# A change to a kernel

A Trainium2 kernel in raw Bass. Each change is traced through the code before it is run; then its result is given, and at the end why.

## The inputs

From the reference program:

~~~python
kernel_name = 'mk_decoder_postln_d1_seqx_r8_d9b96c'
~~~

The reference program's inputs, by name, type and shape:

~~~text
x: float32 [1, 1024, 128]
ctx_1024: float32 [1, 6404, 128]
L0_attn_U: float32 [128, 32]
L0_xattn_Wq: float32 [128, 128]
L0_xattn_bq: float32 [128]
L0_xattn_Wk: float32 [128, 128]
L0_xattn_bk: float32 [128]
L0_xattn_Wv: float32 [128, 128]
L0_xattn_bv: float32 [128]
L0_xattn_Wo: float32 [128, 128]
L0_xattn_bo: float32 [128]
L0_ffn_clip_x: float32 [1]
L0_ffn_clip_down: float32 [1]
L0_ffn_w_gate: float32 [352, 128]
L0_ffn_w_up: float32 [352, 128]
L0_ffn_w_down: float32 [128, 352]
~~~

## The kernel

This version passes the check below. Parts that the changes do not touch are left out, as marked.

~~~python
from contextlib import ExitStack
import concourse.bass as bass
from concourse import mybir
F32 = mybir.dt.float32
BF16 = mybir.dt.bfloat16
I32 = mybir.dt.int32
ALU = mybir.AluOpType
ACT = mybir.ActivationFunctionType
AX = mybir.AxisListType
P = 128
D = 128
R = 32
T = 1024
TQ = T // P
HQ = 512
S = 6404
NT = -(-S // P)
LAST = S - (NT - 1) * P
CT = 3
NC = NT // CT
CK = CT * P
H = 16
DH = D // H
G = 4
NG = H // G
KR = 96
BU = 3
BPC = CT * G // BU
NP = 4
AHEAD = 3
PHASES = NG * (T // HQ)
LAST_UNITS = (CT - 1) * G + 1
LAST_BPC = LAST_UNITS // BU
BPP = (NC - 1) * BPC + LAST_BPC
HALF = NG * BPP
BLOCKS = PHASES * BPP
I = 352
IT = -(-I // P)
ISPANS = [(P, 0, 2), (I - 2 * P, 2, 3)]
EPS = 1e-5
QMAX = 127.0
ROUND = 1.5 * 2.0 ** 23
SCORE_LIMIT = 60.0
SCALE = float(DH) ** -0.5
assert NT == NC * CT and BPC == NP and NC % 4 == 1 and LAST <= P // G
assert LAST_UNITS % BU == 0 and HALF % NP == 0 and BLOCKS % (2 * NP) == 0
def decoder_layer(nc, x, ctx_in, U, Wq, bq, Wk, bk, Wv, bv, Wo, bo, clip_x, clip_down,
                  w_gate, w_up, w_down, out, score_limit=SCORE_LIMIT):
    stack = ExitStack()
    with stack:
        def sb(name, shape, dt=F32):
            return stack.enter_context(nc.sbuf_tensor(name, shape, dt))
        def sem(name):
            return stack.enter_context(nc.semaphore(name))
        k_parts_dram = nc.dram_tensor("k_parts_dram", [NC, 3, P, CK], BF16, kind="Internal")
        q_parts_dram = nc.dram_tensor("q_parts_dram", [2, 3, P, HQ], BF16, kind="Internal")
        shift_dram = nc.dram_tensor("shift_dram", [2, NG, 3, G, HQ], BF16, kind="Internal")
        ps = stack.enter_context(nc.psum_tensor("ps", [P, 8, 512], F32))
        ACC = [6, 7]
# ... lines 60 to 95 left out
        x2 = sb("x2", [P, TQ, D])
        ctx_nat = sb("ctx_nat", [P, 4, CT, D])
        ctx_t = sb("ctx_t", [P, 2, CK])
        kf = sb("kf", [P, 2, CK])
# ... lines 100 to 113 left out
        v_op = sb("v_op", [P, 2, CT, G * (DH + 1)])
        probs = sb("probs", [P, NP, BU, 512])
# ... lines 116 to 162 left out
        k_loaded = [sem("k_loaded0"), sem("k_loaded1")]
        q_loaded = [sem("q_loaded0"), sem("q_loaded1")]
        v_staged = sem("v_staged")
        scores_done, probs_ready, values_done = sem("scores_done"), sem("probs_ready"), sem("values_done")
# ... lines 167 to 173 left out
            def __init__(self, engine, semaphore):
                self.engine, self.semaphore, self.count = engine, semaphore, 0
            def step(self, instruction):
                self.count += 1
                instruction.then_inc(self.semaphore, 1)
                self.engine.wait_ge(self.semaphore, self.count)
# ... lines 180 to 183 left out
        def row_bc(ap):
            v = ap.rearrange("(a n) -> a n", a=1)
            return bass.AP(v.tensor, v.offset, [[0, P], [1, ap.shape[0]]])
        block = stack.enter_context(nc.Block())
        def load_k(sp, slot, chunk, group, signal, counter, count):
            src = k_parts_dram[chunk, 0, group, :].rearrange("(d k) t -> d (k t)", k=G)
            offsets = [sp.snap(src.offset + a * (P * CK)) for a in range(3)]
            sp.wait_ge(counter, count)
            for a in range(3):
                sp.dma_start(k_op[32 * a:32 * a + 24, slot, :, :].rearrange("p k t -> p (k t)"),
                             bass.AP(src.tensor, offsets[a], [[0, 3]] + [list(v) for v in src.ap])
                             ).then_inc(signal, 16)
        def load_q(sp, slot, half, group_rows, group, signal, counter=None, count=None):
            src = q_parts_dram[half, 0, group_rows, :].rearrange("(d k) t -> d (k t)", k=G)
            src = bass.AP(src.tensor, sp.snap(src.offset), [[P * HQ, 3]] + [list(v) for v in src.ap])
            if counter is not None:
                sp.wait_ge(counter, count)
            for a in range(3):
                sp.dma_start(q_op[32 * a:32 * a + 24, slot, :, :].rearrange("p k t -> p (k t)"),
                             src).then_inc(signal, 16)
            sp.dma_start(q_op[24:27, slot, :, :].rearrange("p k t -> p (k t)"),
                         shift_dram[half, group].rearrange("j k t -> j (k t)")).then_inc(signal, 16)
        def general_shift_sp(sp):
            with sp.Fori(0, 2) as half:
# ... lines 208 to 219 left out
        def general_shift_dve(dve):
            with dve.Fori(0, 2 * NG) as n:
                dve.memset(row_max[:], -3.0e38).then_inc(g_max_taken, 1)
                with dve.Fori(0, NC) as c:
                    for k in range(G):
                        dve.wait_ge(g_scores_done, n * (NC * G) + c * G + (k + 2))
                        dve.wait_ge(g_max_taken, n * (2 * NC * G + 1) + c * (2 * G) + (2 * k + 1))
                        dve.tensor_reduce(chunk_max[:, :, k], ps[:, 0:4, 0:CK], AX.X, ALU.max
                                          ).then_inc(g_max_taken, 1)
                        dve.wait_ge(g_max_taken, n * (2 * NC * G + 1) + c * (2 * G) + (2 * k + 2))
                        dve.tensor_tensor(row_max[:, :, k], row_max[:, :, k], chunk_max[:, :, k],
                                          ALU.max).then_inc(g_max_taken, 1)
                dve.wait_ge(g_turned, n + 2)
                dve.tensor_scalar(shift_f[:, 0, :], ps[0:16, 4, 0:P], -1.0, None, ALU.mult
                                  ).then_inc(g_shift_step, 1)
                dve.wait_ge(g_shift_step, 5 * n + 1)
                dve.tensor_copy(shift_parts[:, 0, :], shift_f[:, 0, :]).then_inc(g_shift_step, 1)
                dve.wait_ge(g_shift_step, 5 * n + 2)
                dve.tensor_tensor(shift_f[:, 1, :], shift_f[:, 0, :], shift_parts[:, 0, :],
                                  ALU.subtract).then_inc(g_shift_step, 1)
                dve.wait_ge(g_shift_step, 5 * n + 3)
                dve.tensor_copy(shift_parts[:, 1, :], shift_f[:, 1, :]).then_inc(g_shift_step, 1)
                dve.wait_ge(g_shift_step, 5 * n + 4)
                dve.tensor_tensor(shift_parts[:, 2, :], shift_f[:, 1, :], shift_parts[:, 1, :],
                                  ALU.subtract).then_inc(g_shift_step, 1)
                dve.wait_ge(shift_written, 48 * n + 48)
# ... lines 246 to 262 left out
        def _(sp):
            sp.dma_start(x_nat[:], x_rows).then_inc(x_loaded, 16)
            def load_ctx(c0, k):
                sp.dma_start(ctx_nat[:, k % 4], ctx_rows[:, bass.ds((c0 + k) * CT, CT), :]
                             ).then_inc(ctx_loaded[k % 4], 16)
            def store_k(c0, k):
                sp.wait_ge(k_parts_ready, c0 + (k + 1))
                sp.dma_start(k_parts_dram[c0 + k].rearrange("a p t -> p a t"), k_parts[:, k % 4]
                             ).then_inc(k_parts_written[k % 4], 16)
# ... lines 272 to 283 left out
            sp.dma_start(w_dn[:], w_down).then_inc(ffn_w_loaded, 16)
            for j, clip in enumerate((clip_x, clip_down)):
                sp.dma_start(clips[:, j:j + 1], row_bc(clip)).then_inc(ffn_w_loaded, 16)
            sp.dma_start(wo_sb[:], Wo).then_inc(wo_loaded, 16)
# ... lines 288 to 295 left out
            sp.wait_ge(ctx_turned, last - 3)
            sp.dma_start(ctx_nat[:, 0, 0:CT - 1], ctx_rows[:, last * CT:last * CT + CT - 1, :]
                         ).then_inc(ctx_loaded[0], 16)
            tail = ctx_flat[S - P // G:S, :]
            sp.dma_start(ctx_nat[:, 0, CT - 1],
                         bass.AP(tail.tensor, tail.offset, [[0, G]] + [list(v) for v in tail.ap])
                         ).then_inc(ctx_loaded[0], 16)
# ... lines 303 to 313 left out
            for a in range(3):
                src = k_parts_dram[0, a, 0:32, :].rearrange("(d k) t -> d (k t)", k=G)
                sp.dma_start(k_op[32 * a:32 * a + 24, 0, :, :].rearrange("p k t -> p (k t)"),
                             bass.AP(src.tensor, src.offset, [[0, 3]] + [list(v) for v in src.ap])
                             ).then_inc(k_loaded[0], 16)
            for c in range(NC - 5, NC - 2):
                store_k(c - c % 4, c % 4)
# ... lines 321 to 323 left out
            for c in range(NC - 2, NC):
                store_k(c - c % 4, c % 4)
            for slot in range(4):
                sp.wait_ge(k_parts_written[slot], 16 * len(range(slot, NC, 4)))
            sp.wait_ge(flag_ready, 1)
            with sp.If(sp.value_load(flag[0:1, 0:1]) > 0):
                general_shift_sp(sp)
                sp.wait_ge(shift_written, 48 * 2 * NG)
                load_q(sp, 0, 0, slice(0, 32), 0, g_q_loaded, g_turned, 2 * NG + 1)
            with sp.Fori(0, 2) as half:
                for ph in range(NG):
                    f0 = half * HALF + ph * BPP
                    even = ph % 2
                    def load(slot, before, chunk, group):
                        load_k(sp, slot, chunk, slice(32 * group, 32 * group + 32), k_loaded[slot],
                               scores_done, before + (AHEAD + 2))
                    with sp.Fori(0, NC // 2) as r:
                        load(1 - even, f0 + r * (2 * BPC), r * 2 + 1, ph)
                        load(even, f0 + r * (2 * BPC) + BPC, r * 2 + 2, ph)
                    if ph < NG - 1:
                        load_q(sp, 1 - even, half, slice(32 * ph + 32, 32 * ph + 64), ph + 1,
                               q_loaded[1 - even])
                    else:
                        with sp.If(half < 1):
                            load_q(sp, 1 - even, 1, slice(0, 32), 0, q_loaded[1 - even])
                    load(1 - even, f0 + (NC - 1) * BPC, 0, (ph + 1) % NG)
            sp.wait_ge(k_loaded[0], 48 * (4 * NC + 1))
            sp.wait_ge(dve_tail, TAIL_OUT)
            sp.dma_start(out_rows, res[:]).then_inc(out_written, 16)
            sp.wait_ge(out_written, 16)
        @block.gpsimd
        def _(pool):
            chain = Chain(pool, pool_step)
# ... lines 357 to 368 left out
            for w, turned in ((wk_sb, wk_turned), (wq_sb, wq_turned), (bias_rows, bias_turned)):
                pool.wait_ge(w_loaded, W_LOADS)
                pool.tensor_copy(turned[:].rearrange("p (g d k) -> p g d k", g=NG, k=G),
                                 w[:].rearrange("p (g k d) -> p g d k", g=NG, k=G)
                                 ).then_inc(w_turned, 1)
            def third_part(c0, k):
                pool.wait_ge(k_mid_ready, c0 + (k + 1))
                pool.tensor_tensor(k_parts[:, k % 4, 2, :], kr[:, k % 4, :], k_parts[:, k % 4, 1, :],
                                   ALU.subtract).then_inc(k_parts_ready, 1)
            for k in range(4):
                third_part(0, k)
            chain.step(pool.affine_select(out=last_rows[:], in_=last_rows[:], compare_op=ALU.is_ge,
                                          fill=0.0, base=LAST - P // G, pattern=[[-(P // G), G]],
                                          channel_multiplier=1))
            chain.step(pool.affine_select(out=last_rows[:], in_=last_rows[:], compare_op=ALU.is_ge,
                                          fill=0.0, base=P // G - 1, pattern=[[P // G, G]],
                                          channel_multiplier=-1))
            pool.memset(zeros_bf[:], 0.0)
            pool.memset(v_all[:, :, :, DH:DH + 1], 1.0)
            chain.step(pool.memset(k_op[:], 1.0))
            pool.memset(q_op[:], 0.0).then_inc(consts_ready, 1)
            pool.tensor_copy(ident_bf[:], ident[:])
            pool.memset(ones_row[:], 1.0)
            pool.memset(ones_sq[:], 1.0)
            pool.memset(v_op[:, 1], 1.0)
            pool.memset(probs[:, 2:4], 1.0).then_inc(probs_ready, 2)
            for k in range(4):
                third_part(4, k)
            with pool.Fori(2, NC // 4) as r:
                for k in range(4):
                    third_part(r * 4, k)
            third_part(NC - 1, 0)
            pool.wait_ge(wo_loaded, 32)
            pool.wait_ge(dve_setup, V_X1)
            pool.tensor_tensor(
                x1_bo[:], x1[:],
                bass.AP(bo_bc[:].tensor, bo_bc[:].offset, [list(bo_bc[:].ap[0]), [0, TQ], [1, D]]),
                ALU.add).then_inc(x1_bo_ready, 1)
        @block.scalar
        def _(act):
            chain = Chain(act, act_step)
# ... lines 410 to 417 left out
            act.activation(y_sq[:], y_rhs[0:R, :], ACT.Square).then_inc(act_setup, 1)
            def turn_ctx(c0, k, first):
                act.wait_ge(ctx_turned, c0 + (k + 1))
                if not (first and k < 2):
                    act.wait_ge(v_projected, c0 + (k - 1))
                act.activation(ctx_t[:, k % 2, :], ps[:, k % 2, 0:CK], ACT.Copy).then_inc(ctx_t_ready, 1)
            def whole(c0, k, first):
                act.wait_ge(k_projected, c0 + (k + 1))
                if not (first and k < 2):
                    act.wait_ge(k_r_ready, c0 + (k - 1))
                act.activation(kf[:, k % 2, :], ps[:, 2 + k % 2, 0:CK], ACT.Identity,
                               bias=bias_cols[:, 0:1]).then_inc(kf_ready, 1)
            def first_part(c0, k, first):
                if not first:
                    act.wait_ge(k_parts_written[k % 4], c0 * 4 + 16 * (k // 4))
                act.wait_ge(kf_ready, c0 + (k + 1))
                act.activation(k_parts[:, k % 4, 0, :], kf[:, k % 2, :], ACT.Copy
                               ).then_inc(k_hi_ready, 1)
            def second_part(c0, k):
                act.wait_ge(k_r_ready, c0 + (k + 1))
                act.activation(k_parts[:, k % 4, 1, :], kr[:, k % 4, :], ACT.Copy
                               ).then_inc(k_mid_ready, 1)
            def prepare(c0, k, first, fresh):
                if not fresh or k >= 1:
                    if first and k == 1:
                        act.wait_ge(dve_setup, V_BIAS)
                    whole(c0, k - 1, first)
                turn_ctx(c0, k, first)
                if not fresh or k >= 1:
                    first_part(c0, k - 1, first)
                if not fresh or k >= 3:
                    second_part(c0, k - 3)
# ... lines 450 to 465 left out
            act.activation(o_t[:], ps[:, 4:6, :], ACT.Copy).then_inc(act_setup, 1)
            prepare(4, 0, False, True)
            prepare(4, 1, False, True)
            act.wait_ge(dve_setup, V_VAR)
            act.activation(rstd[:], mean_var[:, :, 1], ACT.Sqrt, bias=eps_col[:]).then_inc(act_setup, 1)
            prepare(4, 2, False, True)
            act.wait_ge(pe_setup, SETUP_X1T)
            act.activation(x_t[:], ps[:, 6:8, :], ACT.Copy).then_inc(act_setup, 1)
            prepare(4, 3, False, True)
            for half in range(2):
                act.wait_ge(pe_setup, SETUP_Q + half)
                chain.step(act.activation(qf[:, half, :], ps[:, 6 + half, :], ACT.Identity,
                                          bias=bias_cols[:, 1:2]))
                act.activation(q_parts[:, half, 0, :], qf[:, half, :], ACT.Copy).then_inc(act_setup, 1)
            with act.Fori(2, NC // 4) as r:
                for k in range(4):
                    prepare(r * 4, k, False, False)
            prepare(NC - 1, 0, False, False)
            whole(NC - 1, 0, False)
            second_part(NC - 1, -2)
            first_part(NC - 1, 0, False)
            second_part(NC - 1, -1)
            second_part(NC - 1, 0)
            act.preload_act_table(ACT.Exp)
            act.wait_ge(k_parts_ready, NC)
            with act.Fori(0, BLOCKS // (2 * NP)) as r:
                for s in range(2 * NP):
                    act.wait_ge(scores_done, r * (2 * NP) + (s + 3 + AHEAD))
                    act.activation(probs[:, s % NP], ps[:, 3 * (s % 2):3 * (s % 2) + 3, :], ACT.Exp,
                                   scale=SCALE).then_inc(probs_ready, 1)
            act.wait_ge(pe_tail, TAIL_ATT_T)
            act.activation(o_t[:], ps[:, 0:2, :], ACT.Copy).then_inc(act_tail, 1)
            act.wait_ge(dve_tail, TAIL_VAR2)
            act.activation(rstd[:], mean_var[:, :, 1], ACT.Sqrt, bias=eps_col[:]).then_inc(act_tail, 1)
            for rows, a, b in ISPANS:
                for i in range(a, b):
                    act.wait_ge(pe_tail, TAIL_GU + i)
                    act.wait_ge(dve_tail, TAIL_XQ)
                    bank = 4 * (i % 2)
                    act.activation(silu[0:rows, i, :], ps[0:rows, bank:bank + 2, :], ACT.Silu,
                                   scale=gu_s[0:rows, 0, i:i + 1]).then_inc(act_tail, 1)
            act.wait_ge(dve_tail, TAIL_VAR3)
            act.activation(rstd[:], mean_var[:, :, 1], ACT.Sqrt, bias=eps_col[:]).then_inc(act_tail, 1)
        def moments(dve, chain, source):
            for j in range(TQ - 1):
                dve.bn_stats(stats[:, j, :], source[:, j, :])
            chain.step(dve.bn_stats(stats[:, TQ - 1, :], source[:, TQ - 1, :]))
            for j in range(TQ - 1):
                dve.bn_aggr(mean_var[:, j, :], stats[:, j, :])
            return dve.bn_aggr(mean_var[:, TQ - 1, :], stats[:, TQ - 1, :])
        def normalise(dve, chain, target, source):
            chain.step(dve.reciprocal(rstd[:], rstd[:]))
            for j in range(TQ):
                last = dve.tensor_scalar(target[:, j, :], source[:, j, :], mean_var[:, j, 0:1],
                                         rstd[:, j:j + 1], ALU.subtract, ALU.mult)
            return last
        @block.vector
        def _(dve):
            chain = Chain(dve, dve_step)
# ... lines 525 to 533 left out
            dve.memset(att_rden[:], 1.0).then_inc(acc_free, 1)
            def split(c0, k, first):
                kk = k % 2
                dve.wait_ge(v_projected, c0 + (k + 1))
                dve.tensor_tensor(
                    v_all[:, bass.ds((c0 + k) * CT, CT), :, 0:DH],
                    ps[:, 4 + kk, 0:CK].rearrange("p (j h d) -> p j h d", j=CT, d=DH),
                    bass.AP(bv_bc[:].tensor, bv_bc[:].offset,
                            [list(bv_bc[:].ap[0]), [0, CT], [DH, H], [1, DH]]),
                    ALU.add).then_inc(v_ready, 1)
                dve.wait_ge(k_hi_ready, c0 + (k + 1))
                if not first:
                    dve.wait_ge(k_parts_ready, c0 + (k - 3))
                dve.tensor_reduce(k_abs[:, bass.ds(c0 + k, 1)], kf[:, kk, :], AX.X, ALU.max,
# ... lines 548 to 560 left out
            def ffn_weights():
# ... lines 562 to 567 left out
                for rows, a, b in ISPANS:
                    dve.tensor_scalar(w_gu_scale[0:rows, :, a:b], w_gu_max[0:rows, :, a:b], 1.0 / QMAX,
                                      None, ALU.mult)
                chain.step(dve.tensor_scalar(w_dn_s[:, 1:2], w_dn_s[:, 0:1], 1.0 / QMAX, None, ALU.mult))
                for rows, a, b in ISPANS:
                    dve.reciprocal(w_gu_inv[0:rows, :, a:b], w_gu_scale[0:rows, :, a:b])
# ... lines 574 to 577 left out
                for w, inv, _ in each:
                    last = dve.tensor_scalar(w, w, inv, QMAX, ALU.mult, ALU.min)
                chain.step(last)
                for w, _, _ in each:
                    last = dve.tensor_scalar(w, w, -QMAX - 1.0, ROUND, ALU.max, ALU.add)
                chain.step(last)
                for w, _, q in each:
                    last = dve.tensor_scalar(q, w, ROUND, None, ALU.subtract)
                dve.tensor_scalar(dn_diag[:], ident[:], w_dn_s[:, 1:2], None, ALU.mult)
                chain.step(last)
            ffn_weights()
# ... lines 589 to 600 left out
            last.then_inc(dve_setup, 1)
            split(4, 0, False)
            dve.wait_ge(act_setup, ACT_STD1)
            last = normalise(dve, chain, x1, res)
            last.then_inc(dve_setup, 1)
            split(4, 1, False)
            split(4, 2, False)
            for half in range(2):
                dve.wait_ge(act_setup, ACT_Q + half)
# ... lines 610 to 616 left out
            dve.wait_ge(act_setup, ACT_SIG)
            chain.step(dve.tensor_scalar(sig[:], sig[:], 1.0, None, ALU.add))
            chain.step(dve.reciprocal(sig[:], sig[:]))
            chain.step(dve.tensor_scalar(sig[:], sig[:], 1.0 / QMAX, None, ALU.mult))
            split(4, 3, False)
            with dve.Fori(2, NC // 4) as r:
                for k in range(4):
                    split(r * 4, k, False)
            split(NC - 1, 0, False)
            dve.wait_ge(k_r_ready, NC)
            dve.wait_ge(v_ready, NC)
            dve.tensor_reduce(kq_max[:, 0:1], k_abs[:], AX.X, ALU.max)
            chain.step(dve.tensor_reduce(kq_max[:, 1:2], q_abs[:], AX.X, ALU.max))
            dve.tensor_tensor(kq_max[:, 2:3], kq_max[:, 0:1], kq_max[:, 1:2], ALU.mult
                              ).then_inc(dve_setup, 1)
            dve.wait_ge(pe_setup, SETUP_BOUND)
            chain.step(dve.tensor_reduce(bound[:, 0:H],
                                         ps[0:1, 1, 0:D].rearrange("p (g d k) -> p g k d", d=DH, k=G),
                                         AX.X, ALU.add))
            chain.step(dve.tensor_reduce(bound[:, H:H + 1], bound[:, 0:H], AX.X, ALU.max))
            dve.tensor_scalar(flag[:], bound[:, H:H + 1], score_limit / SCALE, None, ALU.is_gt
                              ).then_inc(flag_ready, 1)
            dve.wait_ge(flag_ready, 1)
            with dve.If(dve.value_load(flag[0:1, 0:1]) > 0):
                general_shift_dve(dve)
            def stage(slot, before, tile, head):
                dve.wait_ge(values_done, before + (AHEAD + 2))
                dve.tensor_copy(
                    v_op[:, slot].rearrange("p j (h d) -> p j h d", h=G),
                    v_all[:, bass.ds(tile, CT), head:head + G, :]).then_inc(v_staged, 1)
            def copy_acc(parity, blk):
                dve.wait_ge(values_done, blk + (AHEAD + 2))
                dve.tensor_copy(acc_sb[:], ps[:, ACC[parity], :]).then_inc(acc_copied, 1)
            def divide_acc(slot, parity, count):
                dve.wait_ge(acc_turned, count)
                turned = ps[:, ACC[parity], :].rearrange("p (j k d) -> p j k d", j=4, k=G)
                dve.reciprocal(att_rden[:], turned[:, :, :, DH]).then_inc(acc_copied, 1)
                dve.wait_ge(acc_copied, 2 * count)
                rden = att_rden[:].rearrange("p j k -> p (j k)")
                dve.tensor_tensor(
                    att[:, :, bass.ds(slot, 1)].rearrange("p j o k d -> p j (o k) d"),
                    turned[:, :, :, 0:DH],
                    bass.AP(rden.tensor, rden.offset, [list(rden.ap[0]), [G, 4], [1, G], [0, DH]]),
                    ALU.mult).then_inc(acc_free, 1)
            dve.tensor_tensor(v_all[:, NT - 1].rearrange("p (g k) d -> p g k d", k=G),
                              v_all[:, NT - 1].rearrange("p (g k) d -> p g k d", k=G),
                              bass.AP(last_rows[:].tensor, last_rows[:].offset,
                                      [list(last_rows[:].ap[0]), [0, NG], [1, G], [0, DH + 1]]),
                              ALU.mult).then_inc(v_ready, 1)
            dve.wait_ge(v_ready, NC + 1)
            with dve.Fori(0, 2) as half:
                for ph in range(NG):
                    f0 = half * HALF + ph * BPP
                    even, head = ph % 2, ph * G
                    stage(even, f0 - LAST_BPC, 0, head)
                    copy_acc(1 - even, f0)
                    stage(1 - even, f0, CT, head)
                    divide_acc(half * NG + ph, 1 - even, half * NG + (ph + 1))
                    with dve.Fori(1, NC // 2) as r:
                        c = r * 2
                        stage(even, f0 + c * BPC - BPC, c * CT, head)
                        stage(1 - even, f0 + c * BPC, c * CT + CT, head)
                    stage(even, f0 + (NC - 2) * BPC, (NC - 1) * CT, head)
            copy_acc(1, BLOCKS)
            divide_acc(PHASES, 1, PHASES + 1)
            dve.wait_ge(x1_bo_ready, 1)
            for b in range(2):
                dve.wait_ge(pe_tail, TAIL_WO + b)
                last = dve.tensor_tensor(res[:, 4 * b:4 * b + 4, :].rearrange("p j d -> p (j d)"),
                                         ps[:, WO_BANKS[b], :],
                                         x1_bo[:, 4 * b:4 * b + 4, :].rearrange("p j d -> p (j d)"),
                                         ALU.add)
            chain.step(last)
            last = moments(dve, chain, res)
            last.then_inc(dve_tail, 1)
            dve.wait_ge(pe_tail, TAIL_DN_BC)
            dve.tensor_copy(dn_bc[:], ps[:, 4, 0:D]).then_inc(dve_tail, 1)
            dve.wait_ge(pe_tail, TAIL_W_T)
            wt = ps[:, 5, :].bitcast(BF16)
# ... lines 696 to 704 left out
            dve.wait_ge(dve_tail, TAIL_X2)
            def global_scale(column, signal):
                dve.wait_ge(pe_tail, signal)
                dve.tensor_reduce(gmax_row[:, column:column + 1], ps[0:1, 2, 0:P], AX.X, ALU.max
                                  ).then_inc(dve_tail, 1)
                dve.wait_ge(pe_tail, signal + 1)
                chain.step(dve.tensor_scalar(act_s[:, 2 * column:2 * column + 1], ps[:, 2, P:P + 1],
                                             sig[:, column:column + 1], None, ALU.mult))
                chain.step(dve.reciprocal(act_s[:, 2 * column + 1:2 * column + 2],
                                          act_s[:, 2 * column:2 * column + 1]))
# ... lines 715 to 717 left out
            dve.tensor_scalar(x2_t, ps[:, 0:2, :].rearrange("p b t -> p (b t)"), act_s[:, 1:2], QMAX,
                              ALU.mult, ALU.min)
            for rows, a, b in ISPANS:
                last = dve.tensor_scalar(gu_s[0:rows, :, a:b], w_gu_scale[0:rows, :, a:b],
                                         act_s[0:rows, 0:1], None, ALU.mult)
            chain.step(last)
            chain.step(dve.tensor_scalar(x2_t, x2_t, -QMAX - 1.0, ROUND, ALU.max, ALU.add))
            dve.tensor_scalar(xq_t[:], x2_t, ROUND, None, ALU.subtract).then_inc(dve_tail, 1)
            for rows, a, b in ISPANS:
                for i in range(a, b):
# ... lines 728 to 739 left out
            for rows, a, b in ISPANS:
                hv = h_f[0:rows, a:b, :].rearrange("p k t -> p (k t)")
                chain.step(dve.tensor_scalar(hv, hv, act_s[0:rows, 3:4], QMAX, ALU.mult, ALU.min))
                chain.step(dve.tensor_scalar(hv, hv, -QMAX - 1.0, ROUND, ALU.max, ALU.add))
                dve.tensor_scalar(hq[0:rows, a:b, :].rearrange("p k t -> p (k t)"), hv, ROUND, None,
                                  ALU.subtract).then_inc(dve_tail, 1)
            for b in range(2):
# ... lines 747 to 760 left out
        def _(pe):
# ... lines 762 to 773 left out
            pe.transpose(ps[:, 5, 0:2], bias_turned[:], ident[0:2, 0:2]).then_inc(pe_setup, 1)
            def turn(c0, k, first):
                pe.wait_ge(ctx_loaded[k % 4], c0 * 4 + 16)
                if not (first and k < 2):
                    pe.wait_ge(ctx_t_ready, c0 + (k - 1))
                for j in range(CT):
                    last = pe.transpose(ps[:, k % 2, P * j:P * j + P], ctx_nat[:, k % 4, j, :], ident[:])
                last.then_inc(ctx_turned, 1)
            def project(c0, k, first):
                pe.wait_ge(ctx_t_ready, c0 + (k + 1))
                if not (first and k < 2):
                    pe.wait_ge(kf_ready, c0 + (k - 1))
                    pe.wait_ge(v_ready, c0 + (k - 1))
                pe.matmul(ps[:, 2 + k % 2, 0:CK], wk_turned[:], ctx_t[:, k % 2, :],
                          start=True, stop=True).then_inc(k_projected, 1)
                for j in range(CT):
                    last = pe.matmul(ps[:, 4 + k % 2, P * j:P * j + P],
                                     ctx_t[:, k % 2, P * j:P * j + P], wv_sb[:], start=True, stop=True)
                last.then_inc(v_projected, 1)
            def prepare(c0, k):
                turn(c0, k, False)
                project(c0, k - 1, False)
            turn(0, 0, True)
            turn(0, 1, True)
            project(0, 0, True)
            turn(0, 2, True)
            pe.wait_ge(act_setup, 1)
            pe.wait_ge(dve_setup, V_YL)
# ... lines 802 to 805 left out
            project(0, 1, True)
            turn(0, 3, True)
            pe.wait_ge(dve_setup, V_NROW)
            for j in range(TQ):
# ... lines 810 to 814 left out
            def attend(j):
                pe.wait_ge(attn_e_ready, j + 1)
                for b in range(2):
                    last = pe.matmul(ps[:, 4 + b, :], x_nat[:, j, :], attn_e[:, j, HQ * b:HQ * b + HQ],
                                     start=(j == 0), stop=(j == TQ - 1), skip_group_check=True)
                if j == TQ - 1:
                    last.then_inc(attn_o_done, 1)
# ... lines 822 to 839 left out
            last.then_inc(pe_setup, 1)
            turn(4, 0, False)
            prepare(4, 1)
            prepare(4, 2)
            pe.wait_ge(dve_setup, V_X1)
            for j in range(TQ):
                last = pe.transpose(ps[:, 6 + j // 4, P * (j % 4):P * (j % 4) + P], x1[:, j, :], ident[:])
            last.then_inc(pe_setup, 1)
            prepare(4, 3)
            pe.wait_ge(act_setup, ACT_X1T)
            for half in range(2):
                pe.matmul(ps[:, 6 + half, :], wq_turned[:], x_t[:, HQ * half:HQ * half + HQ],
                          start=True, stop=True).then_inc(pe_setup, 1)
            with pe.Fori(2, NC // 4) as r:
                for k in range(4):
                    prepare(r * 4, k)
            pe.wait_ge(act_setup, ACT_Q + 1)
            pe.wait_ge(consts_ready, 1)
            for parity, (signal, ahead) in enumerate(((values_done, AHEAD), (scores_done, AHEAD + 2))):
                pe.matmul(ps[:, ACC[parity], :], zeros_bf[:, 0:P], zeros_bf[:], start=True, stop=True,
                          skip_group_check=True).then_inc(signal, ahead)
            pe.wait_ge(ctx_loaded[0], 16 * (NC // 4) + 32)
            pe.wait_ge(ctx_t_ready, NC - 2)
            for j in range(CT):
                last = pe.transpose(ps[:, 0, P * j:P * j + P], ctx_nat[:, 0, j, :], ident[:])
            last.then_inc(ctx_turned, 1)
            project(NC - 1, -1, False)
            project(NC - 1, 0, False)
            pe.wait_ge(dve_setup, V_KQ)
            pe.transpose(ps[0:1, 1, 0:P], kq_max[:, 2:3], ident[:]).then_inc(pe_setup, 1)
            pe.wait_ge(flag_ready, 1)
            with pe.If(pe.value_load(flag[0:1, 0:1]) > 0):
                general_shift_pe(pe)
                pe.wait_ge(g_q_loaded, 64 * (2 * NG + 1))
            pe.wait_ge(v_ready, NC)
            pe.wait_ge(kf_ready, NC)
            def scores(slot, q, ph, last_chunk, s):
                for u in range(BU):
                    bank = BU * ((ph + s) % 2) + u
                    j, k = divmod(s * BU + u, G)
                    if last_chunk and j == CT - 1:
                        for k in range(G):
                            a = P // G * k
                            last = pe.matmul(ps[a:a + P // G, bank, :],
                                             k_op[0:KR, slot, k, P * j + a:P * j + a + P // G],
                                             q_op[0:KR, q, k, :], start=True, stop=True,
                                             skip_group_check=True)
                    else:
                        last = pe.matmul(ps[:, bank, :], k_op[0:KR, slot, k, P * j:P * j + P],
                                         q_op[0:KR, q, k, :], start=True, stop=True)
                last.then_inc(scores_done, 1)
            def values(slot, parity, block, last_chunk, s, first_chunk=False):
                for u in range(BU):
                    j, k = divmod(s * BU + u, G)
                    for k in range(G) if last_chunk and j == CT - 1 else (k,):
                        last = pe.matmul(ps[32 * k:32 * k + DH + 1, ACC[parity], :],
                                         v_op[:, slot, j, (DH + 1) * k:(DH + 1) * (k + 1)],
                                         probs[:, block % NP, u, :], start=first_chunk and j == 0,
                                         stop=True, skip_group_check=True)
                last.then_inc(values_done, 1)
            def chunk(ph, odd, f, v_count, next_k, new_phase=False, last_chunk=False, phase_count=None):
                slot, q = (ph + odd) % 2, ph % 2
                blocks = LAST_BPC if last_chunk else BPC
                for s in range(blocks):
                    pe.wait_ge(probs_ready, f + (s + 1))
                    scores(slot, q, ph, last_chunk, s)
                    if s == 2:
                        pe.wait_ge(v_staged, v_count)
                        if new_phase:
                            pe.wait_ge(acc_free, phase_count)
                    if s == blocks - 1:
                        pe.wait_ge(k_loaded[1 - slot], next_k)
                    block = ph * BPP + s - 2
                    if s >= 2:
                        values(slot, q, block, last_chunk, s - 2, new_phase)
                    elif new_phase:
                        values(1 - slot, 1 - q, block, True, LAST_BPC + s - 2)
                    else:
                        values(1 - slot, q, block, False, BPC + s - 2)
                if new_phase:
                    turn_acc(1 - q, phase_count)
            def turn_acc(parity, count):
                pe.wait_ge(acc_copied, 2 * count - 1)
                for j in range(4):
                    last = pe.transpose(ps[:, ACC[parity], P * j:P * j + P], acc_sb[:, P * j:P * j + P],
                                        ident[:])
                last.then_inc(acc_turned, 1)
            pe.wait_ge(k_loaded[0], 48)
            with pe.Fori(0, 2) as half:
                for ph in range(NG):
                    f0 = half * HALF + ph * BPP
                    def loads(m):
                        return half * (2 * 48 * NC) + (m // 2 + 1) * 48
                    m0 = ph * NC
                    v0 = half * (NG * NC) + m0
                    pe.wait_ge(q_loaded[ph % 2], half * 128 + (64 * (ph // 2) + 64))
                    chunk(ph, 0, f0, v0 + 1, loads(m0 + 1), new_phase=True,
                          phase_count=half * NG + (ph + 1))
                    with pe.Fori(0, NC // 4 - 1) as i:
                        for c in range(1, 5):
                            chunk(ph, c % 2, f0 + i * (4 * BPC) + c * BPC, v0 + i * 4 + (c + 1),
                                  i * 96 + loads(m0 + c + 1))
                    for c in range(NC - 4, NC):
                        chunk(ph, c % 2, f0 + c * BPC, v0 + (c + 1), loads(m0 + c + 1),
                              last_chunk=c == NC - 1)
            for s in range(2):
                pe.wait_ge(probs_ready, BLOCKS + 1 + s)
                values((PHASES * NC - 1) % 2, 1, BLOCKS + s - 2, True, LAST_BPC + s - 2)
            turn_acc(1, PHASES + 1)
            pe.wait_ge(acc_free, PHASES + 2)
            for j in range(TQ):
                half, st = divmod(j, 4)
                last = pe.transpose(ps[:, half, P * st:P * st + P],
                                    att[:, st, 1 + 4 * half:5 + 4 * half].rearrange("p g k d -> p (g k d)"),
                                    ident[:])
            last.then_inc(pe_tail, 1)
            pe.wait_ge(act_tail, 1)
            for j in range(TQ):
                last = pe.matmul(ps[:, WO_BANKS[j // 4], P * (j % 4):P * (j % 4) + P],
                                 o_t[:, P * j:P * j + P], wo_sb[:], start=True, stop=True)
                if j % 4 == 3:
                    last.then_inc(pe_tail, 1)
            pe.matmul(ps[:, 4, 0:D], ones_sq[:], dn_diag[:], start=True, stop=True).then_inc(pe_tail, 1)
# ... lines 963 to 975 left out
            for j in range(TQ):
                pe.transpose(ps[:, j // 4, P * (j % 4):P * (j % 4) + P], x2[:, j, :], ident[:])
            def spread_max(column, at, first):
                pe.wait_ge(dve_tail, at)
                pe.transpose(ps[0:1, 2, 0:P], gmax[:, column:column + 1], ident[:]).then_inc(pe_tail, 1)
                pe.wait_ge(dve_tail, at + 1)
                pe.matmul(ps[:, 2, P:P + 1], ones_row[:], gmax_row[:, first:first + 1], start=True,
                          stop=True).then_inc(pe_tail, 1)
            spread_max(0, TAIL_GM2, 0)
# ... lines 985 to 1005 left out
W_LOADS = 16 * 6
FFN_LOADS = 16 * 7
SETUP_XT, SETUP_YT, SETUP_BIAS, SETUP_NROW, SETUP_NCOL, SETUP_OT, SETUP_X1T = 1, 2, 3, 4, 5, 6, 7
SETUP_Q = 8
SETUP_BOUND = 10
# ... lines 1011 to 1013 left out
WO_BANKS = [6, 2]
TAIL_VAR2, TAIL_X2, TAIL_GM2, TAIL_XQ = 1, 7, 8, 10
TAIL_GU_FREE = 10
TAIL_GM3, TAIL_HQ, TAIL_VAR3, TAIL_OUT = 14, 17, 18, 19
ACT_STD2, ACT_SILU, ACT_STD3 = 2, 3, 6
_INS = ['x', 'ctx_1024', 'L0_attn_U', 'L0_xattn_Wq', 'L0_xattn_bq', 'L0_xattn_Wk', 'L0_xattn_bk',
        'L0_xattn_Wv', 'L0_xattn_bv', 'L0_xattn_Wo', 'L0_xattn_bo', 'L0_ffn_clip_x',
        'L0_ffn_clip_down', 'L0_ffn_w_gate', 'L0_ffn_w_up', 'L0_ffn_w_down']
def kernel(**inputs):
# ... lines 1023 to 1028 left out
    for name in _INS:
        a = _np.ascontiguousarray(inputs[name])
        arrays[f"in_{name}_dram"] = a
        args.append(nc.dram_tensor(f"in_{name}_dram", a.shape, _mybir.dt.from_np(a.dtype),
                                   kind="ExternalInput").ap())
    args.append(nc.dram_tensor("out_0_dram", (1, T, D), F32, kind="ExternalOutput").ap())
# ... lines 1035 to 1038 left out
~~~

## The check

Each version is built for the chip and then run in the instruction-level simulator with its race detector on. The run must end, and the outputs must be finite and agree with the reference within bounds. A version can fail by a data race, a semaphore race, a deadlock, NaN or inf, wrong values, a read of memory that it has not written, or a refusal by the build. The simulator fills memory that was never written with NaN and refuses most reads of bytes that still belong to an earlier tile.

## Change 1, to the kernel above

~~~diff
--- before.py
+++ after.py
@@ -27,7 +27,7 @@
 BU = 3
 BPC = CT * G // BU
 NP = 4
-AHEAD = 3
+AHEAD = 5
 PHASES = NG * (T // HQ)
 LAST_UNITS = (CT - 1) * G + 1
 LAST_BPC = LAST_UNITS // BU
@@ -336,7 +336,7 @@
                     even = ph % 2
                     def load(slot, before, chunk, group):
                         load_k(sp, slot, chunk, slice(32 * group, 32 * group + 32), k_loaded[slot],
-                               scores_done, before + (AHEAD + 2))
+                               scores_done, before + AHEAD)
                     with sp.Fori(0, NC // 2) as r:
                         load(1 - even, f0 + r * (2 * BPC), r * 2 + 1, ph)
                         load(even, f0 + r * (2 * BPC) + BPC, r * 2 + 2, ph)
@@ -391,7 +391,7 @@
             pool.memset(ones_row[:], 1.0)
             pool.memset(ones_sq[:], 1.0)
             pool.memset(v_op[:, 1], 1.0)
-            pool.memset(probs[:, 2:4], 1.0).then_inc(probs_ready, 2)
+            pool.memset(probs[:, 1:4], 1.0).then_inc(probs_ready, 2)
             for k in range(4):
                 third_part(4, k)
             with pool.Fori(2, NC // 4) as r:
@@ -490,7 +490,7 @@
             act.wait_ge(k_parts_ready, NC)
             with act.Fori(0, BLOCKS // (2 * NP)) as r:
                 for s in range(2 * NP):
-                    act.wait_ge(scores_done, r * (2 * NP) + (s + 3 + AHEAD))
+                    act.wait_ge(scores_done, r * (2 * NP) + (s + 1 + AHEAD))
                     act.activation(probs[:, s % NP], ps[:, 3 * (s % 2):3 * (s % 2) + 3, :], ACT.Exp,
                                    scale=SCALE).then_inc(probs_ready, 1)
             act.wait_ge(pe_tail, TAIL_ATT_T)
@@ -639,13 +639,13 @@
             dve.wait_ge(flag_ready, 1)
             with dve.If(dve.value_load(flag[0:1, 0:1]) > 0):
                 general_shift_dve(dve)
-            def stage(slot, before, tile, head):
-                dve.wait_ge(values_done, before + (AHEAD + 2))
+            def stage(slot, m, tile, head):
+                dve.wait_ge(values_done, m * CT + 1)
                 dve.tensor_copy(
                     v_op[:, slot].rearrange("p j (h d) -> p j h d", h=G),
                     v_all[:, bass.ds(tile, CT), head:head + G, :]).then_inc(v_staged, 1)
-            def copy_acc(parity, blk):
-                dve.wait_ge(values_done, blk + (AHEAD + 2))
+            def copy_acc(parity, m):
+                dve.wait_ge(values_done, m * CT + (CT + 1))
                 dve.tensor_copy(acc_sb[:], ps[:, ACC[parity], :]).then_inc(acc_copied, 1)
             def divide_acc(slot, parity, count):
                 dve.wait_ge(acc_turned, count)
@@ -666,18 +666,17 @@
             dve.wait_ge(v_ready, NC + 1)
             with dve.Fori(0, 2) as half:
                 for ph in range(NG):
-                    f0 = half * HALF + ph * BPP
+                    m = half * (NG * NC) + ph * NC
                     even, head = ph % 2, ph * G
-                    stage(even, f0 - LAST_BPC, 0, head)
-                    copy_acc(1 - even, f0)
-                    stage(1 - even, f0, CT, head)
+                    stage(even, m, 0, head)
+                    copy_acc(1 - even, m)
+                    stage(1 - even, m + 1, CT, head)
                     divide_acc(half * NG + ph, 1 - even, half * NG + (ph + 1))
                     with dve.Fori(1, NC // 2) as r:
-                        c = r * 2
-                        stage(even, f0 + c * BPC - BPC, c * CT, head)
-                        stage(1 - even, f0 + c * BPC, c * CT + CT, head)
-                    stage(even, f0 + (NC - 2) * BPC, (NC - 1) * CT, head)
-            copy_acc(1, BLOCKS)
+                        stage(even, m + r * 2, r * (2 * CT), head)
+                        stage(1 - even, m + r * 2 + 1, r * (2 * CT) + CT, head)
+                    stage(even, m + (NC - 1), (NC - 1) * CT, head)
+            copy_acc(1, PHASES * NC)
             divide_acc(PHASES, 1, PHASES + 1)
             dve.wait_ge(x1_bo_ready, 1)
             for b in range(2):
@@ -855,7 +854,7 @@
                     prepare(r * 4, k)
             pe.wait_ge(act_setup, ACT_Q + 1)
             pe.wait_ge(consts_ready, 1)
-            for parity, (signal, ahead) in enumerate(((values_done, AHEAD), (scores_done, AHEAD + 2))):
+            for parity, (signal, ahead) in enumerate(((values_done, 1), (scores_done, AHEAD))):
                 pe.matmul(ps[:, ACC[parity], :], zeros_bf[:, 0:P], zeros_bf[:], start=True, stop=True,
                           skip_group_check=True).then_inc(signal, ahead)
             pe.wait_ge(ctx_loaded[0], 16 * (NC // 4) + 32)
@@ -888,36 +887,33 @@
                         last = pe.matmul(ps[:, bank, :], k_op[0:KR, slot, k, P * j:P * j + P],
                                          q_op[0:KR, q, k, :], start=True, stop=True)
                 last.then_inc(scores_done, 1)
-            def values(slot, parity, block, last_chunk, s, first_chunk=False):
-                for u in range(BU):
-                    j, k = divmod(s * BU + u, G)
-                    for k in range(G) if last_chunk and j == CT - 1 else (k,):
-                        last = pe.matmul(ps[32 * k:32 * k + DH + 1, ACC[parity], :],
-                                         v_op[:, slot, j, (DH + 1) * k:(DH + 1) * (k + 1)],
-                                         probs[:, block % NP, u, :], start=first_chunk and j == 0,
-                                         stop=True, skip_group_check=True)
+            def values(slot, ph, j, last_chunk, first=False):
+                for k in range(G):
+                    block, u = divmod(j * G + (0 if last_chunk and j == CT - 1 else k), BU)
+                    last = pe.matmul(ps[32 * k:32 * k + DH + 1, ACC[ph % 2], :],
+                                     v_op[:, slot, j, (DH + 1) * k:(DH + 1) * (k + 1)],
+                                     probs[:, (ph * BPP + block) % NP, u, :], start=first, stop=True,
+                                     skip_group_check=True)
                 last.then_inc(values_done, 1)
-            def chunk(ph, odd, f, v_count, next_k, new_phase=False, last_chunk=False, phase_count=None):
+            def chunk(ph, odd, f, v_count, next_k, new_phase=False, last_chunk=False, phase_count=None,
+                      turn=False):
                 slot, q = (ph + odd) % 2, ph % 2
-                blocks = LAST_BPC if last_chunk else BPC
-                for s in range(blocks):
+                for s in range(LAST_BPC if last_chunk else BPC):
                     pe.wait_ge(probs_ready, f + (s + 1))
                     scores(slot, q, ph, last_chunk, s)
                     if s == 2:
+                        pe.wait_ge(k_loaded[1 - slot], next_k)
+                    if s == 3:
                         pe.wait_ge(v_staged, v_count)
                         if new_phase:
                             pe.wait_ge(acc_free, phase_count)
-                    if s == blocks - 1:
-                        pe.wait_ge(k_loaded[1 - slot], next_k)
-                    block = ph * BPP + s - 2
-                    if s >= 2:
-                        values(slot, q, block, last_chunk, s - 2, new_phase)
+                        values(slot, ph, 0, False, first=new_phase)
                     elif new_phase:
-                        values(1 - slot, 1 - q, block, True, LAST_BPC + s - 2)
-                    else:
-                        values(1 - slot, q, block, False, BPC + s - 2)
-                if new_phase:
-                    turn_acc(1 - q, phase_count)
+                        values(1 - slot, (ph - 1) % NG, s, True)
+                    elif s < 2:
+                        values(1 - slot, ph, s + 1, False)
+                    elif turn:
+                        turn_acc(1 - q, phase_count)
             def turn_acc(parity, count):
                 pe.wait_ge(acc_copied, 2 * count - 1)
                 for j in range(4):
@@ -935,16 +931,18 @@
                     pe.wait_ge(q_loaded[ph % 2], half * 128 + (64 * (ph // 2) + 64))
                     chunk(ph, 0, f0, v0 + 1, loads(m0 + 1), new_phase=True,
                           phase_count=half * NG + (ph + 1))
+                    chunk(ph, 1, f0 + BPC, v0 + 2, loads(m0 + 2), turn=True,
+                          phase_count=half * NG + (ph + 1))
                     with pe.Fori(0, NC // 4 - 1) as i:
-                        for c in range(1, 5):
+                        for c in range(2, 6):
                             chunk(ph, c % 2, f0 + i * (4 * BPC) + c * BPC, v0 + i * 4 + (c + 1),
                                   i * 96 + loads(m0 + c + 1))
-                    for c in range(NC - 4, NC):
+                    for c in range(NC - 3, NC):
                         chunk(ph, c % 2, f0 + c * BPC, v0 + (c + 1), loads(m0 + c + 1),
                               last_chunk=c == NC - 1)
-            for s in range(2):
-                pe.wait_ge(probs_ready, BLOCKS + 1 + s)
-                values((PHASES * NC - 1) % 2, 1, BLOCKS + s - 2, True, LAST_BPC + s - 2)
+            for j in range(CT):
+                pe.wait_ge(probs_ready, BLOCKS + min(j + 1, 2))
+                values((PHASES * NC - 1) % 2, NG - 1, j, True)
             turn_acc(1, PHASES + 1)
             pe.wait_ge(acc_free, PHASES + 2)
             for j in range(TQ):
~~~

### Trace

1. The diff, hunk by hunk:
- `AHEAD` goes from 3 to 5.
- `load_k` threshold becomes `before + AHEAD` on `scores_done`.
- Pool memsets `probs[:, 1:4]` instead of slots 2 and 3, still `then_inc(probs_ready, 2)`.
- ACT's exp wait becomes `s + 1 + AHEAD`.
- `stage` and `copy_acc` wait on `values_done` by chunk number `m`.
- The DVE loop passes chunk numbers.
- The seeding matmuls give `values_done` 1 and `scores_done` AHEAD.
- `values` takes one key tile `j` for four heads. In `chunk`, `k_loaded` is waited at `s == 2`, `v_staged` and `acc_free` at `s == 3`, and `turn_acc` moves to chunk 1.
- The PE chunk loop is repartitioned, and the closing loop runs over `CT` tiles.

2. Constants. NT = 51, NC = 17, BPC = 4, LAST_UNITS = 9, LAST_BPC = 3, BPP = 67, HALF = 268, BLOCKS = 536. The asserts still hold: 268 % 4 = 0 and 536 % 8 = 0.

3. `scores_done` base. It was 5 (AHEAD + 2 with AHEAD 3) and is now 5. The load threshold was before + 5 and still is. The exp threshold was n + 6 and is n + 6. These three hunks leave the numbers unchanged.

4. Does exp overwrite a probs slot still being read? Block n writes slot n % 4 after scores n complete. In chunk c+1 PE issues scores 0, tile 1 of c, scores 1, tile 2 of c, scores 2, scores 3, tile 0 of c+1. Tile 0 reads units 0..3 (blocks 0, 1), tile 1 units 4..7 (blocks 1, 2), tile 2 units 8..11 (blocks 2, 3). Block 0's last reader precedes scores 0 of c+1; block 1's precedes scores 1; blocks 2 and 3's precede scores 2. The Trainium skill (TensorE page) says matmuls start and complete in program order, so the scores increment covers those readers.

5. Are the probs written before being read? The wait `f + (s + 1)` minus the seed 2 gives the exps finished. Tile 0 at s = 3 has f + 2, so blocks 0 and 1. Tile 1 at the next s = 0 has through block 2. Tile 2 at s = 1 has through block 3. At the phase change, the last chunk's tile 0 at s = 0 has its blocks 0 and 1, and tile 1 at s = 1 has block 2. The readers sit before scores 1, 2 and 3, whose exps reuse those slots. Both directions are covered.

6. The first phantom chunk. With half 0 and ph 0, `(ph - 1) % NG` = 3 and 201 % 4 = 1, so tile 0 reads slots 1, 2, tile 1 slots 2, 3, tile 2 slot 3. The memset covers 1 to 3, and `v_op[:, 1]` was set to 1.0. The target is ACC[1] = bank 7, zeroed by the seeding matmul. Nothing unwritten is read.

7. `values_done` counts. Seed 1, three for the phantom, three per chunk. `stage(m)` overwrites the slot of chunk m-2, whose last call gives 1 + 3 + 3(m-1) = 3m + 1: matches. `copy_acc(m)` needs chunk m-1: 3m + 4, matches. The last one asks 136*3 + 4 = 412, and the total is 1 + 3 + 408 = 412. No hang from these.

8. `turn_acc` in chunk 1 at s = 2 waits `acc_copied` 2*count - 1. DVE's `copy_acc` needs the phantom or previous phase's calls, finished at chunk 0 s = 2. DVE then stages m+1 and waits `acc_turned`; stage m+2 follows the divide, and PE needs it only at chunk 2 s = 3. There is no cycle. `acc_free >= p + 1` at s = 3 of phase p means the divide read of that bank, done in phase p-1, has finished. In `values`, `start=first` falls once per quadrant k, so no group's bits are cleared by another (PSUM page: zero region is bank × quadrants).

9. Chunk partition: 0, 1, then 3 × (2..5), reaching 13, then 14..16. Seventeen in total, and the `i * 96` and `i * 4` terms match four chunks. The `k_loaded` wait at s = 2 asks for a load gated only by the previous chunk's scores, so moving it earlier for full chunks does not block.

10. Does every chunk wait for its staged V? The only line is `pe.wait_ge(v_staged, v_count)`, now under `if s == 3:`. A full chunk runs s = 0..3. The last chunk runs `range(LAST_BPC)` = 0, 1, 2, so s never reaches 3 and its `v_count` = v0 + 17 is never waited for there. Before the change the wait stood at `s == 2`, which the last chunk does reach.

11. Where the last chunk's V is read. Phase 0, chunk 16 uses slot 0. Phase 1 chunk 0 has slot 1 and at s = 0 runs `values(1 - slot, (ph - 1) % NG, s, True)`, reading `v_op[:, 0]`. DVE writes that slot in `stage(even, m + (NC - 1), ...)`, the 17th stage. The latest V wait on PE before that read is in chunk 15 at s = 3, `v_staged >= 16`. The next is phase 1 chunk 0 at s = 3, `v_staged >= 18`, after tiles 0, 1 and 2 have all been issued.

12. Could another wait order it? Stage 17 may start when `values_done` reaches 49, at chunk 15 s = 1. Between then and the read PE waits on `probs_ready` (ACT, which waits on `scores_done`), `k_loaded` and `q_loaded` (SP, gated by `scores_done` for K). `acc_free >= 2` comes at s = 3, too late, and stands for an earlier divide. None descends from DVE's 17th copy. The write of `v_op[:, 0]` and PE's read are therefore unordered.

13. Does the end of the kernel repeat this? The closing loop waits `probs_ready` only, then reads `v_op[:, 1]` of stage 136. No `v_staged >= 136` is waited for. The same hole appears at all eight phase ends.

14. Weighing. In time DVE has several blocks of slack, so the numbers may well come out right, but the race detector judges ordering, and the pair is unordered on every schedule. Counts, PSUM banks and probs slots close. The left-out bodies (kernel, split, general_shift_pe, general_shift_sp, ffn_weights) cannot add a wait between these printed PE lines. The forecast is a data race on `v_op` between the last chunk's stage copy and the values matmuls.

Verdict before the run: it fails with a data race (chance of passing: 4 in 100).

### Result

The version failed with a data race.

~~~text
RaceCondition: Single-core race (core 0)
READ(v_op) without proper synchronization with prior op WRITE(v_op) which is DVE instruction #162, but this READ is only synchronized with DVE instructions through #161.
Prior Instruction I-1439 : DVE TensorCopy wait:S[values_done]>=R[DVE_tmp_1436] out=[dt.float32@v_op_set:[[216, 128], [1, 108]]] in=[dt.float32@v_all_set+6912:[[7344, 128], [144, 3], [1, 36]]]  update:S[v_staged]++1
Current Instruction I-2620 :  PE Matmult out=[dt.float32@ps_set+3072:[[4096, 9], [1, 512]]] in=[dt.float32@probs_set:[[6144, 128], [1, 512]], dt.float32@v_op_set:[[216, 128], [1, 9]]] start_tensor_calc=False stop_tensor_calc=True tile_size=(128, 32) tile_position=(0, 0) 
~~~

## Trying a fix

Steps 10 and 11 found it. The WRITE reads `v_all_set+6912`, tile 48 at 144 elements each, so it is phase 0's `stage(even, m + (NC - 1), ...)`. The READ at `ps_set+3072`, bank 6, is chunk 16's tile 0. The last chunk needs its `v_staged` wait at `s == 2`, which also covers the closing loop of step 13.

~~~diff
--- before.py
+++ after.py
@@ -904,4 +904,6 @@
                     if s == 2:
                         pe.wait_ge(k_loaded[1 - slot], next_k)
+                        if last_chunk:
+                            pe.wait_ge(v_staged, v_count)
                     if s == 3:
                         pe.wait_ge(v_staged, v_count)
~~~

The last chunk now waits for `v_staged` at `v0 + 17`, or 136 at the very end, before any read of its V. In phase 0 the 17th stage needs `values_done` 49, reached in chunk 15 at `s == 1`, so no cycle forms. Stage counts per phase sum to 17. Probs slots, bank order and `values_done` totals close on recount. The remaining risk is a second fault later in the run, since the first stopped it at the phase change. Chance of passing: 92 in 100.

The patched version passed the check.

The pass confirms that the added wait orders every last chunk's copy before its reads, in the closing loop too; the patched version was not run on a chip. The patch cures the fault. It orders slightly more than the reads need: PE cannot issue the next phase's first scores until the 17th copy is done. Waits before the `new_phase` values at s = 0 and before the closing loop would also do.

## Why change 1 failed

The rule comes from the message: a read must be ordered after the write it depends on, for example by a wait that counts that write or by a chain of waits that leads back to it. The kernel before the change met it because its V wait stood at `s == 2`, a trip that the last chunk also runs.

The Trainium skill (architecture page) calls engines unsynchronised without semaphores and unsynced access a real hazard, so a late DVE copy would give stale V on a chip (not run).

The trace in hindsight. The forecast was right, by the real cause. Steps 10 to 12 decided it. The message names only the first phase's end; step 13's holes at the other phase ends and in the closing loop were not reported separately, and the patched version's wait covers them all. Its pass agrees with steps 4 to 9 that the probs slots, the `values_done` counts, the moved `turn_acc` and the chunk partition hold in the simulator.

To carry over. When a wait moves to a later trip of an unrolled loop, check that the shortest variant of the loop still reaches that trip; where it does not, look for another wait before the deferred reads.
